# A change to a kernel

A Trainium2 kernel in raw Bass. Each change is traced through the code before it is run; then its result is given, and at the end why.

## The inputs

The reference program's inputs, by name, type and shape:

~~~text
x: float32 [8, 96, 64, 64]
L0_conv_in_proj_w: float32 [384, 96]
L0_conv_conv_w: float32 [192, 1, 4]
L0_conv_conv_b: float32 [192]
L0_conv_x_proj_w: float32 [38, 192]
L0_conv_dt_proj_w: float32 [192, 6]
L0_conv_dt_proj_b: float32 [192]
L0_conv_A_log: float32 [192, 16]
L0_conv_D: float32 [192]
L0_conv_out_proj_w: float32 [96, 192]
L0_conv_ln_gamma: float32 [96]
L0_conv_ln_beta: float32 [96]
L1_attn_Wqkv: float32 [96, 288]
L1_attn_bqkv: float32 [288]
L1_attn_Wff: float32 [96, 96]
L1_attn_bff: float32 [96]
L1_ffn_W1: float32 [384, 96]
L1_ffn_b1: float32 [384]
L1_ffn_W2: float32 [96, 384]
L1_ffn_b2: float32 [96]
~~~

## The kernel

This version passes the check below. Parts that the changes do not touch are left out, as marked.

~~~python
import numpy as np
import concourse.bass as bass
from concourse import mybir
from contextlib import ExitStack
B, C, L = 8, 96, 4096
INNER, STATE, TAPS, RANK = 192, 16, 4, 6
HEADS, HIDDEN = 6, 384
T = 512
CH = L // T
HALO = TAPS - 1
S = T + 1
LOW = 128
HIGH = INNER - LOW
NSUB = 4
QUADS = 6
QUAD = 4
# ... lines 17 to 24 left out
H = T // 2
W2 = T + H
SPIN = 256
AHEAD = 2
# ... lines 29 to 38 stand in the diff
FEED_ACT = [("hc1", 4), ("yc", 5), ("ln", 2), ("rs", 2), ("hc0", 3), ("sq", 1), ("hc2", 3)]
FEED_DVE = [("q8", 3), ("x2", 0), ("hb0", 4), ("hb2", 4), ("hb1", 4), ("h8", 4), ("yb", 5)]
OVER = 1
def build(nc, I, cols, out):
# ... lines 43 to 48 left out
    with ctx:
        def sb(name, shape, dt=f32):
            return ctx.enter_context(nc.sbuf_tensor(name, shape, dt))
# ... lines 52 to 55 left out
        LAST = B * CH - 1
# ... lines 57 to 67 left out
        def place(k):
            return (k if known(k) else k.c) % CH
        def there(k):
            return not known(k) or 0 <= k <= LAST
        def early(k):
            return not known(k) or 0 <= k <= LAST - CH
        def inside(k):
            return 0 <= k <= LAST - CH - OVER
        def later(k):
            return not known(k) or CH <= k <= LAST
        def ahead(k):
            return not known(k) or FIRST * CH <= k <= LAST
        def count(k, per, more=0):
            return k * per + more if known(k) else k.first[per] + (k.c * per + more)
        def kept(k):
            return count(k, 16, 16 * (CH + 2) + 16)
        class Progress:
            def __init__(self, name, per=1, exists=there):
                self.sem, self.per, self.exists = sem(name), per, exists
            def at(self, k, n=None):
                return count(k, self.per, LEAD * self.per + (self.per if n is None else n))
        class ByBatch(Progress):
            def at(self, k, n=None):
                return batch(k) * self.per + (LEAD * self.per + (self.per if n is None else n))
# ... lines 92 to 99 stand in the diff
        def pieces(tile, cols):
            views = {}
            for name, (rows, shape, at) in cols.items():
# ... lines 103 to 108 left out
        tx = flat[0:C, 0:CH * T].rearrange("p (k t) -> p k t", t=T)
        tn = flat[0:C + 1, CH * T:2 * CH * T].rearrange("p (k t) -> p k t", t=T)
# ... lines 111 to 138 left out
        xg = sb("xg", [128, GT])
        un = sb("un", [C, HALO + T])
# ... lines 141 to 149 stand in the diff
        D = sb("D", [128, NDBU, QUAD, T + 1])[:, :, :, 0:T]
        bc_d = nc.dram_tensor("bc_d", (2, 2, STATE, T), f32).ap()
        lo_d = nc.dram_tensor("lo_d", (2, 2, 32, QUAD, T), f32).ap()
        hi_d = nc.dram_tensor("hi_d", (2, 2, 32, 2, T), f32).ap()
        yv = sb("yv", [LOW, W2])
# ... lines 155 to 166 left out
        x1s = nc.dram_tensor("x1s", (B, C, L), f32).ap()
        ths = nc.dram_tensor("ths", (B, C, L), f32).ap()
# ... lines 169 to 178 left out
        Y, PB, G0, G1, G2, G3 = bank("Y"), bank("PB"), bank("G0"), bank("G1"), bank("G2"), bank("G3")
        w_in, w_rest, once_in, cwb_in = sem("w_in"), sem("w_rest"), sem("once_in"), sem("cwb_in")
        w_act, w_dve = sem("w_act"), sem("w_dve")
        w_conv, w_fold, w_ready = sem("w_conv"), sem("w_fold"), sem("w_ready")
# ... lines 183 to 188 left out
        b_in = [sem("b_in0"), sem("b_in1")]
        c_in = [sem("c_in0"), sem("c_in1")]
        d_in = [sem("d_in0"), sem("d_in1")]
        u_in = [sem("u_in0"), sem("u_in1")]
# ... lines 193 to 198 left out
        o_out, x1_out, th_out = sem("o_out"), sem("x1_out"), sem("th_out")
        x1_in, th_in = sem("x1_in"), sem("th_in")
        late_x, late_t = sem("late_x"), sem("late_t")
# ... lines 202 to 205 left out
        front_mm = Progress("front_mm", 4)
        z_kept = sem("z_kept")
        silued = Progress("silued", 4)
        back_mm = Progress("back_mm", 3)
        st_done = Progress("st_done")
        sp_done = Progress("sp_done", 3)
# ... lines 212 to 218 stand in the diff
        skipped = Progress("skipped")
        gated = Progress("gated", 2)
        post_mm = Progress("post_mm", 6)
        post_act = Progress("post_act", 5)
        post_ln = Progress("post_ln", 2)
        post_dve = Progress("post_dve", 3)
        x1_sum, x1_done = Progress("x1_sum"), Progress("x1_done")
        fold_mm, fold_ev = ByBatch("fold_mm", 4), ByBatch("fold_ev", 4, early)
        f_apply, last_tokens = sem("f_apply"), sem("last_tokens")
        f_x2, f_cen, f_sq, f_var = (Progress(n, 1, inside) for n in ("f_x2", "f_cen", "f_sq", "f_var"))
        f_ln, f_rs, f_q8 = (Progress(n, 1, inside) for n in ("f_ln", "f_rs", "f_q8"))
        f_up, f_h16, f_hb, f_h8 = (
            Progress("f_up", 3, inside), Progress("f_h16", 3, inside), Progress("f_hb", 3, inside),
            Progress("f_h8", 1, inside))
        f_down, f_y16, f_yb, f_out = (Progress(n, 1, inside) for n in ("f_down", "f_y16", "f_yb", "f_out"))
# ... lines 234 to 249 left out
        def freed(progress, k, n=None):
            if not progress.exists(k):
                return False
            nc.tensor.wait_ge(progress.sem, progress.at(k, n))
            return True
        def steps_to(k, s):
            return 2 if known(k) and k == 0 and s == 3 else 1
# ... lines 257 to 280 left out
        def low(buf, s):
            return buf[:, 0:QUAD, :]
# ... lines 283 to 294 left out
        def _(sp_eng):
# ... lines 296 to 347 left out
            def spill(k, w):
                done, src, spread_in = ((dl_done, dl, d_in), (du_done, du, u_in))[w]
# ... lines 350 to 366 left out
            def spread(k, w, n, dst, landed):
# ... lines 368 to 370 left out
                else:
                    sp_eng.wait_ge(sp_out[w], count(k, 48, 48))
                if n == 0:
                    sp_eng.dma_start(dst[:, 0:QUAD, :], copies(lo_d[p, w], QUAD)).then_inc(landed[0], 16)
                else:
                    sp_eng.dma_start(dst[:, QUAD:QUADS, :], copies(hi_d[p, w], 2)).then_inc(landed[1], 16)
            def spread_delta(k, n):
                sp_eng.wait_ge(exp_done.sem, exp_done.at(k - 1, (4, 6)[n] * QUAD))
# ... lines 379 to 389 stand in the diff
                return half.partition_broadcast(32)
# ... lines 391 to 397 stand in the diff
                sp_eng.wait_ge(bc_out, count(k, 16, 16))
                sp_eng.wait_ge(hc_done.sem, hc_done.at(k - 1, 5 + n))
                sp_eng.dma_start(Cs[:, n, :, :].rearrange("p w t -> p (w t)"),
                                 states(place(k) % 2, 1, n)).then_inc(c_in[n], 16)
            def load_x1(m):
                sp_eng.wait_ge(x1_out, kept(m))
                if there(m - XS):
                    sp_eng.wait_ge(o_out, kept(m - XS))
                own_wait(sp_eng)
                t = place(m) * T
                sp_eng.dma_start(xt[:, m % XS, :], x1s[batch(m), :, t:t + T]).then_inc(x1_in, 16)
            def load_th(m):
                sp_eng.wait_ge(th_out, kept(m))
# ... lines 411 to 413 left out
                sp_eng.dma_start(tn1[0:C, m % XS, :], ths[batch(m), :, t:t + T]).then_inc(th_in, 16)
            def store(m):
                sp_eng.wait_ge(f_out.sem, f_out.at(m))
# ... lines 417 to 431 stand in the diff
                    load_front(g + 2)
                if early(g - 13) and g < LAST + 2:
# ... lines 434 to 471 left out
                if known(g) and g == -AHEAD:
                    sp_eng.dma_start(kept_w[:, soon:], I["kept"][:, soon:]).then_inc(w_rest, 16)
                    sp_eng.dma_start(gx[1], xb[1]).then_inc(gx_in[2], 16)
                    sp_eng.dma_start(gx[2], xb[2]).then_inc(gx_in[3], 16)
                if known(g) and g == LAST + 1:
# ... lines 477 to 483 stand in the diff
            for m in LEFT[OVER:]:
                sp_eng.wait_ge(f_out.sem, f_out.at(m))
                t = place(m) * T
                sp_eng.dma_start(out[batch(m), :, t:t + T], x1_of(m)).then_inc(o_out, 16)
            sp_eng.wait_ge(o_out, kept(LAST))
        @block.gpsimd
        def _(pool):
            credit(nc.gpsimd, by_pool)
            def first_delta_u():
                pool.wait_ge(dl_low, 1)
                pool.wait_ge(silued.sem, silued.at(0, 2))
# ... lines 495 to 497 left out
            def delta_u(k):
# ... lines 499 to 502 left out
                pool.wait_ge(dl_done.sem, dl_done.at(k))
                pool.wait_ge(silued.sem, silued.at(k, 2))
                if there(k - 1):
                    pool.wait_ge(sp_out[1], count(k - 1, 48, 48))
                nc.gpsimd.tensor_tensor(du[:, :], dl[:, :], u[:, place(k) % 2, :], ALU.mult)\
                    .then_inc(du_done.sem, 1)
            def inputs(k, s, done=dbu_p.sem):
# ... lines 510 to 523 stand in the diff
                if k == LAST and s == QUADS - 1:
                    nc.gpsimd.tensor_tensor(R[:, s, 0:2, 0:T], R[:, s, 0:2, 1:S],
                                            Cs[:, 1, 0, :].unsqueeze(1).to_broadcast([128, 2, T]),
                                            ALU.mult).then_inc(hc_done.sem, 1)
                    return
                nc.gpsimd.tensor_tensor(shaped(R[:, s, :, 0:T], s), shaped(R[:, s, :, 1:S], s), of_states(Cs, s),
                                        ALU.mult).then_inc(hc_done.sem, 1)
            def iteration(g):
                if there(g - 1):
                    product(g - 1, 5)
                if there(g):
# ... lines 535 to 551 stand in the diff
                nc.gpsimd.tensor_tensor(x1_of(m), y16[:, :], x1_of(m), ALU.add).then_inc(f_out.sem, 1)
            for m in LEFT[:-1]:
                late_result(m)
        @block.scalar
        def _(act):
# ... lines 557 to 564 left out
            def chunk_mean(k):
                act.wait_ge(s_in, count(k, 16, 16 - 16 * FIRST * CH))
                if place(k) == 0:
                    act.wait_ge(gn_aggr.sem, gn_aggr.at(k - CH))
                i, j = place(k) // 2, 3 * (place(k) % 2)
                nc.scalar.activation(xg[:, :], xg[:, :], ACT.Identity, scale=1.0 / GT,
                                     accum_out=bsa[:, i, j + 1:j + 2]).then_inc(gn_mean.sem, 1)
            def chunk_dev(k):
                act.wait_ge(gn_mean.sem, gn_mean.at(k))
                i, j = place(k) // 2, 3 * (place(k) % 2)
                nc.scalar.activation(xg[:, :], xg[:, :], ACT.Square, scale=-1.0 * GT, bias=bsa[:, i, j + 1:j + 2],
                                     accum_out=bsa[:, i, j + 2:j + 3]).then_inc(gn_dev.sem, 1)
            def group_square(k, src, n):
# ... lines 578 to 586 left out
            def group_scale(k, src, n):
# ... lines 588 to 636 left out
            def parts(k, v, src):
# ... lines 638 to 643 left out
                nc.scalar.activation(dl[:, part(v)], src[:, 0:T - H * v], ACT.Exp).then_inc(sp_done.sem, 1)
            def softplus(k):
                act.wait_ge(sp_done.sem, sp_done.at(k, 2))
                nc.scalar.activation(dl[:, :], dl[:, :], ACT.Ln, bias=1.0).then_inc(sp_done.sem, 1)
            def put_b(k, s):
                if k == 0 and s == 1:
                    return
                h, w = LOWS[s]
                if s == 3 and place(k + 3) == 0 and later(k + 3):
# ... lines 653 to 659 stand in the diff
                nc.scalar.copy(PB[:, :], Cs[:, 1, 1, :]).then_inc(last_c, 1)
            def decay(k, s, q):
                j = QUAD * s + q
                if q == 0:
                    act.wait_ge(d_in[0 if s in LOWS else 1], count(k, 16, 16))
                act.wait_ge(scanned.sem, scanned.at(k, j + 1 - NDA))
# ... lines 666 to 668 left out
            def square(k, n, src):
                act.wait_ge(post_mm.sem, post_mm.at(k, 1 + 2 * n))
                act.wait_ge(post_mm.sem, post_mm.at(k, 2) if n else post_mm.at(k - 1, 4))
                nc.scalar.activation(sq[:, :], src[0:C, :], ACT.Square).then_inc(post_act.sem, 1)
            def inv_ln(k, n, src):
                act.wait_ge(post_mm.sem, post_mm.at(k, 2 + 2 * n))
                act.wait_ge(post_dve.sem, post_dve.at(k, 1) if n else post_dve.at(k - 1, 2))
                nc.scalar.activation(rs[:, :], src[0:C, :], ACT.Ln, bias=epsn[0:C, :]).then_inc(post_ln.sem, 1)
            def inv_std(k, n):
                act.wait_ge(post_ln.sem, post_ln.at(k, n + 1))
                nc.scalar.activation(rs[:, :], rs[:, :], ACT.Exp, scale=-0.5).then_inc(post_act.sem, 1)
# ... lines 680 to 707 left out
            def square_x2(m, src):
                act.wait_ge(f_cen.sem, f_cen.at(m))
                act.wait_ge(f_var.sem, f_var.at(m - 1))
                nc.scalar.activation(fsq[:, :], src[0:C, :], ACT.Square).then_inc(f_sq.sem, 1)
            def inv_ln_x2(m, src):
                act.wait_ge(f_var.sem, f_var.at(m))
                act.wait_ge(f_q8.sem, f_q8.at(m - 1))
                nc.scalar.activation(frs[:, :], src[0:C, :], ACT.Ln, bias=epsn[0:C, :]).then_inc(f_ln.sem, 1)
# ... lines 716 to 718 left out
            def hidden(m, n, src):
                act.wait_ge(f_up.sem, f_up.at(m, n + 1))
                act.wait_ge(f_h8.sem, f_h8.at(rounded(m)))
                nc.scalar.copy(h16_of(m)[:, n, :], src[:, :]).then_inc(f_h16.sem, 1)
# ... lines 723 to 726 left out
            def hidden_round(m):
                act.wait_ge(f_hb.sem, f_hb.at(m))
                act.wait_ge(f_down.sem, f_down.at(m - 1))
                own_wait(nc.scalar)
                nc.scalar.activation(h8[:, :, :], h16[:, :, :], ACT.Relu, saturate=False).then_inc(f_h8.sem, 1)
            def result(m, src):
                act.wait_ge(f_x2.sem, f_x2.at(m))
                nc.scalar.copy(x1_of(m), src[0:C, :]).then_inc(f_out.sem, 1)
            def output(m, src):
                act.wait_ge(f_down.sem, f_down.at(m))
                used = f_x2 if m - 1 <= LAST - 12 else f_out
                act.wait_ge(used.sem, used.at(m - 1))
                nc.scalar.copy(y16[:, :], src[0:C, :]).then_inc(f_y16.sem, 1)
            def output_bias(m):
                act.wait_ge(f_y16.sem, f_y16.at(m))
                nc.scalar.activation(y16[:, :], y16[:, :], ACT.Identity, bias=b2q[:, :]).then_inc(f_yb.sem, 1)
# ... lines 743 to 865 stand in the diff
                for h in range(2):
                    last_square(0, h, DA[h])
                token_copy(k - 1, G0)
                for h in range(2):
                    last_ln(0, h, (G3, Y)[h])
# ... lines 871 to 933 left out
        def _(dve):
# ... lines 935 to 983 left out
            dve.wait_ge(w_ready, 1)
            def aggregate(k):
                if known(k) and k < FIRST * CH:
                    return
                dve.wait_ge(gn_dev.sem, gn_dev.at(k + CH - 1))
                dve.wait_ge(gn_act.sem, gn_act.at(k - CH))
                own_wait(nc.vector)
                nc.vector.bn_aggr(mv[:, batch(k) % FIRST, :], bsa[:, :, :]).then_inc(gn_aggr.sem, 1)
            def inputs(k, s):
                dve.wait_ge(scanned.sem, scanned.at(k, QUAD * (s + 1 - NDBU)))
                if k == 0 and s == 1:
# ... lines 995 to 1020 stand in the diff
                nc.vector.tensor_tensor_scan(R[:, s, q, 1:S], DA[j % NDA][:, :], D[:, s % NDBU, q, :], before,
                                             ALU.mult, ALU.add).then_inc(scanned.sem, 1)
# ... lines 1023 to 1035 left out
            def gate(k, v):
                dve.wait_ge(summed.sem, summed.at(k, 4 + 2 * v))
                dve.wait_ge(post_mm.sem, post_mm.at(k - 1, 1))
                nc.vector.tensor_tensor(yv[:, part(v)], Y[:, 0:T - H * v], z[:, k % ZS, part(v)], ALU.mult).then_inc(gated.sem, 1)
            def scale_out(k, o):
                dve.wait_ge(post_act.sem, post_act.at(k, 2))
                nc.vector.scalar_tensor_tensor(out=o[0:C, :], in0=o[0:C, :], scalar=gam, in1=rs[:, :],
                                               op0=ALU.mult, op1=ALU.mult).then_inc(post_dve.sem, 1)
# ... lines 1044 to 1064 left out
            def gram(k, o):
# ... lines 1066 to 1072 left out
            def fold(k, n, o):
# ... lines 1074 to 1081 left out
                else:
                    if there(k - CH - 1):
                        dve.wait_ge(f_x2.sem, f_x2.at(k - CH - 1))
                    nc.vector.tensor_copy(MT[:, batch(k) % 2, :, :], both).then_inc(fold_ev.sem, 1)
            def norm_x2(m, o):
                dve.wait_ge(f_rs.sem, f_rs.at(m))
                dve.wait_ge(f_up.sem, f_up.at(m - 1))
                own_wait(nc.vector)
                nc.vector.tensor_tensor(q8[:, :], o[0:C, :], frs[:, :], ALU.mult, saturate=False).then_inc(f_q8.sem, 1)
            def result(m, o):
                dve.wait_ge(f_x2.sem, f_x2.at(m))
                dve.wait_ge(f_yb.sem, f_yb.at(m))
                nc.vector.tensor_tensor(x1_of(m), o[0:C, :], y16[:, :], ALU.add).then_inc(f_out.sem, 1)
# ... lines 1095 to 1159 stand in the diff
                gate(k, 0)
                dve.wait_ge(last_c, 1)
                dve.wait_ge(scanned.sem, scanned.at(k))
                nc.vector.tensor_tensor(R[:, 5, 2:4, 0:T], R[:, 5, 2:4, 1:S],
                                        PB[:, :].unsqueeze(1).to_broadcast([128, 2, T]), ALU.mult).then_inc(last_product, 1)
                token_norm(k - 1, G0)
                result(m - 2, G2)
                gate(k, 1)
                for h in range(2):
# ... lines 1169 to 1176 stand in the diff
                for h in range(2):
                    last_copy(h, DA[h])
                norm_x2(m, G2)
                gram(k, G1)
                for n in range(1, 5):
                    fold(LEFT[OVER], n, DA[1])
# ... lines 1183 to 1217 left out
        def _(pe):
# ... lines 1219 to 1227 left out
            def group_centre(k, o):
                pe.wait_ge(gn_aggr.sem, gn_aggr.at(k))
                mean = mv[:, batch(k) % FIRST, 0:1]
                one(o[:, 0:1], off_group, mean)
                one(o[0:C, 1:2], of_group, mean).then_inc(gn_mm.sem, 1)
# ... lines 1233 to 1243 left out
            def conv(k, v, o, taps=range(TAPS)):
# ... lines 1245 to 1255 left out
            def z_proj(k, v, o, to=0):
                if v == 0:
                    last = one(o[:, :], wz[:, 0:LOW], un[:, HALO:])
                else:
                    for rows, cs in halves():
                        last = one(o[rows, to:to + H], wz[:, LOW:LOW + HIGH], un[:, HALO + cs.start:HALO + cs.stop])
                last.then_inc(front_mm.sem, 1)
# ... lines 1263 to 1269 left out
            def dt_proj(k, v, o):
# ... lines 1271 to 1279 left out
            def sum_states(k, s):
# ... lines 1281 to 1293 left out
            def add_skip(k, v):
# ... lines 1295 to 1331 left out
            def centre(k, o):
                pe.wait_ge(x1_done.sem, x1_done.at(k))
                one(o[0:C, :], cen, x1[:, :]).then_inc(post_mm.sem, 1)
# ... lines 1335 to 1339 left out
            def gram(k, o):
# ... lines 1341 to 1347 left out
            def fold(k, n, o):
# ... lines 1349 to 1362 left out
            def landed(m):
                if early(m):
# ... lines 1365 to 1372 stand in the diff
                        pe.wait_ge(half_dve[h], 3)
                        pe.wait_ge(half_mm[h], 3)
# ... lines 1375 to 1377 left out
            def centre_tokens(m, o):
                if place(m) == 0:
                    pe.wait_ge(fold_ev.sem, fold_ev.at(m))
# ... lines 1381 to 1387 left out
            def x2_plain(m, o):
                mm(o[0:C, :], ident, x1_of(m), start=False, stop=False)
# ... lines 1390 to 1410 left out
            def iteration(g):
                if g == 0:
                    pe.wait_ge(w_ready, 1)
# ... lines 1414 to 1438 stand in the diff
                    x_proj(g + 1, G3)
                if inside(g - 11):
                    ((place(g - 10) == 0 and freed(fold_ev, g - 10, 4)) or freed(silued, g + 1))
# ... lines 1442 to 1455 stand in the diff
                    (freed(f_y16, g - 11) or (place(g - 10) == 0 and freed(fold_ev, g - 10, 4))
                     or freed(silued, g + 1))
                    out_proj(g - 1, G1)
                if inside(g - 10):
# ... lines 1460 to 1521 stand in the diff
                if there(g + 2):
                    ((place(g - 9) == 0 and freed(fold_ev, g - 9, 3)) or freed(f_h16, g - 10, 3)
# ... lines 1524 to 1530 stand in the diff
                x2_sum(m - 2, G2)
                add_skip(k, 1)
                sum_states(k, 4)
                sum_states(k, 5)
                pe.wait_ge(scanned.sem, scanned.at(k))
# ... lines 1536 to 1573 left out
            def beginning():
# ... lines 1575 to 1577 left out
                z_proj(0, 1, DA[1])
                pe.wait_ge(w_rest, 16)
                x_proj(0, G0)
                dt_proj(0, 0, G3)
                dt_proj(0, 1, G0)
                one(PB[0:C + 1, 0:2 * C].rearrange("p (v c) -> p v c", c=C), wfT, idcen).then_inc(w_fold, 1)
# ... lines 1584 to 1591 stand in the diff
            def late_apply(m):
                landed(m)
                pe.wait_ge(f_x2.sem, f_x2.at(m - 1))
                one(LATE_APPLY[0:C, :], MT[:, batch(m) % 2, 0, :], tokens_of(m)).then_inc(f_apply, 1)
                if m == LEFT[0]:
                    down(m - 1, G3)
# ... lines 1598 to 1614 left out
def kernel(x, L0_conv_in_proj_w, L0_conv_conv_w, L0_conv_conv_b, L0_conv_x_proj_w, L0_conv_dt_proj_w,
# ... lines 1616 to 1641 left out
    same = (row[:, None] // 4 == row[None, :] // 4) / 4.0
# ... lines 1643 to 1671 left out
    kept = {
# ... lines 1673 to 1690 left out
        whole, where, at = np.zeros((128, width), np.float32), {}, 0
# ... lines 1692 to 1712 left out
~~~

## The check

Each version is built for the chip and then run in the instruction-level simulator with its race detector on. The run must end, and the outputs must be finite and agree with the reference within bounds. A version can fail by a data race, a semaphore race, a deadlock, NaN or inf, wrong values, a read of memory that it has not written, or a refusal by the build. The simulator fills memory that was never written with NaN and refuses most reads of bytes that still belong to an earlier tile.

## Change 1, to the kernel above

~~~diff
--- before.py
+++ after.py
@@ -29,10 +29,10 @@
 ON = 5
 LOWS = {0: (0, 0), 1: (0, 1), 2: (1, 0), 3: (1, 1)}
 HIGHS = {4: 0, 5: 1}
-FRONT = (4, 1, 3, 2)
+FRONT = (3, 1, 4, 2)
 BY_DVE = {0: 1, 1: 2, 3: 3}
-BY_POOL = {2: 1, 4: 2, 5: 4}
-SHARED, BY_BOTH = 5, 4
+BY_POOL = {2: 1, 3: 2, 4: 3, 5: 4}
+SPLIT = {3: 240}
 NDBU = 3
 NDA = 2
 FEED_PE = [("apply", 0), ("up1", 4), ("down", 5), ("var", 2), ("up0", 3), ("up2", 3), ("cen", 1)]
@@ -92,8 +92,9 @@
         class Ahead(Progress):
             def at(self, k):
                 return count(k, 1, LEAD + 1 - FIRST * CH)
-        R = sb("R", [128, QUADS, QUAD, S])
-        flat = R[:, :, :, :].rearrange("p s q t -> p (s q t)")
+        rows_of_R = sb("R", [128, QUADS, QUAD, S + 3])
+        R = rows_of_R[:, :, :, 0:S]
+        flat = rows_of_R[:, :, :, :].rearrange("p s q t -> p (s q t)")
         gx = [flat[:, n * ROW:(n + 1) * ROW].rearrange("p (k t) -> p k t", t=T) for n in range(FIRST)]
         stage = flat[:, FIRST * ROW:QUADS * QUAD * S]
         cwb = stage[0:C, 0:1024].rearrange("p (t c) -> p t c", c=2 * LOW)
@@ -141,9 +142,9 @@
         u = sb("u", [LOW, 2, W2])
         z = sb("z", [LOW, ZS, W2])
         st = sb("st", [128, T])
-        Bs = sb("Bs", [128, 2, 2, T])
-        Cs = sb("Cs", [128, 2, 2, T])
-        dl = sb("dl", [LOW, W2])
+        Bs = sb("Bs", [128, 4 * T + 16])[:, 1:1 + 4 * T].rearrange("p (h w t) -> p h w t", h=2, w=2)
+        Cs = sb("Cs", [128, 4 * T + 16])[:, 2:2 + 4 * T].rearrange("p (h w t) -> p h w t", h=2, w=2)
+        dl = sb("dl", [LOW, W2 + 16])[:, 3:3 + W2]
         du = sb("du", [LOW, W2])
         ds = sb("ds", [128, QUADS, T])
         us = sb("us", [128, QUADS, T])
@@ -212,7 +213,7 @@
         dl_done, du_done = Progress("dl_done"), Progress("du_done")
         exp_done = Progress("exp_done", BLOCKS)
         b_put = Progress("b_put", 3)
-        dbu_d, dbu_p = Progress("dbu_d", 4), Progress("dbu_p", 4)
+        dbu_d, dbu_p = Progress("dbu_d", 3), Progress("dbu_p", 4)
         scanned = Progress("scanned", BLOCKS)
         hc_done = Progress("hc_done", QUADS)
         summed = Progress("summed", QUADS)
@@ -379,11 +380,8 @@
                 spread(k, 0, n, ds, d_in)
             def spread_du(k, n):
                 if n == 0:
-                    sp_eng.wait_ge(dbu_d.sem, dbu_d.at(k - 1, BY_DVE[3]))
-                    sp_eng.wait_ge(dbu_p.sem, dbu_p.at(k - 1, BY_POOL[2]))
-                else:
-                    sp_eng.wait_ge(dbu_d.sem, dbu_d.at(k - 1, BY_BOTH))
-                    sp_eng.wait_ge(dbu_p.sem, dbu_p.at(k - 1, BY_POOL[5]))
+                    sp_eng.wait_ge(dbu_d.sem, dbu_d.at(k - 1))
+                sp_eng.wait_ge(dbu_p.sem, dbu_p.at(k - 1, 2 + 2 * n))
                 spread(k, 1, n, us, u_in)
             def states(p, w, n):
                 half = bc_d[p, w].rearrange("(n s w) t -> n s (w t)", n=2, w=2)[n]
@@ -391,7 +389,7 @@
             def load_b(k, n):
                 sp_eng.wait_ge(bc_out, count(k, 16, 16))
                 sp_eng.wait_ge(dbu_d.sem, dbu_d.at(k - 1, 2 + n))
-                sp_eng.wait_ge(dbu_p.sem, dbu_p.at(k - 1, BY_POOL[4 + n]))
+                sp_eng.wait_ge(dbu_p.sem, dbu_p.at(k - 1, 3 + n))
                 sp_eng.dma_start(Bs[:, n, :, :].rearrange("p w t -> p (w t)"),
                                  states(place(k) % 2, 0, n)).then_inc(b_in[n], 16)
             def load_c(k, n):
@@ -417,15 +415,19 @@
                 own_wait(sp_eng)
                 t = place(m) * T
                 sp_eng.dma_start(out[batch(m), :, t:t + T], xt[:, m % XS, :]).then_inc(o_out, 16)
-            def load_late():
-                sp_eng.wait_ge(summed.sem, summed.at(LAST))
-                sp_eng.wait_ge(x1_out, kept(LAST - 1))
-                sp_eng.wait_ge(th_out, kept(LAST - 1))
-                src = slice(0, (CH - 1) * T)
-                sp_eng.dma_start(tx[:, 0:CH - 1, :], x1s[B - 1, :, src].rearrange("c (k t) -> c k t", t=T)).then_inc(late_x, 16)
-                sp_eng.dma_start(tn[0:C, 0:CH - 1, :], ths[B - 1, :, src].rearrange("c (k t) -> c k t", t=T))\
+            def late_part(k, n):
+                src = slice(place(k) * T, place(k + n) * T)
+                at = slice(place(k), place(k + n))
+                sp_eng.wait_ge(x1_out, kept(k + n - 1))
+                sp_eng.wait_ge(th_out, kept(k + n - 1))
+                sp_eng.wait_ge(summed.sem, summed.at(LAST, 2))
+                sp_eng.dma_start(tx[:, at, :], x1s[B - 1, :, src].rearrange("c (k t) -> c k t", t=T)).then_inc(late_x, 16)
+                sp_eng.wait_ge(summed.sem, summed.at(LAST, 4))
+                sp_eng.dma_start(tn[0:C, at, :], ths[B - 1, :, src].rearrange("c (k t) -> c k t", t=T))\
                     .then_inc(late_t, 16)
             def iteration(g):
+                if g == LAST + 1:
+                    late_part(LAST + 1 - CH, CH - 2)
                 if there(g) and g > 0:
                     load_c(g, 0)
                 if there(g + 2):
@@ -477,7 +479,7 @@
                     store(g - 12)
                     load_x1(g - 9)
                     load_th(g - 9)
-                    load_late()
+                    late_part(LAST - 1, 1)
                 if g > LAST + 1 and early(g - 12):
                     store(g - 12)
             iterations(sp_eng, iteration)
@@ -510,14 +512,17 @@
                 pool.wait_ge(scanned.sem, scanned.at(k, QUAD * (s + 1 - NDBU)))
                 pool.wait_ge(b_in[pair(s)], count(k, 16, 16))
                 pool.wait_ge(u_in[0 if s in LOWS else 1], count(k, 16, 16))
-                if s == SHARED:
-                    nc.gpsimd.tensor_tensor(D[:, s % NDBU, 0:2, :], us[:, QUAD:QUADS, :],
-                                            Bs[:, 1, 0, :].unsqueeze(1).to_broadcast([128, 2, T]),
-                                            ALU.mult).then_inc(done, 1)
-                    nc.gpsimd.tensor_tensor(D[:, s % NDBU, 2, :], us[:, QUAD, :], Bs[:, 1, 1, :], ALU.mult).then_inc(done, 1)
-                    return
                 nc.gpsimd.tensor_tensor(shaped(D[:, s % NDBU, :, :], s), low(us, s) if s in LOWS else high(us),
                                         of_states(Bs, s), ALU.mult).then_inc(done, 1)
+            def rest(k, s):
+                cs = slice(SPLIT[s], T)
+                h, w = LOWS[s]
+                pool.wait_ge(scanned.sem, scanned.at(k, QUAD * (s + 1 - NDBU)))
+                pool.wait_ge(b_in[h], count(k, 16, 16))
+                pool.wait_ge(u_in[0], count(k, 16, 16))
+                nc.gpsimd.tensor_tensor(D[:, s % NDBU, :, cs], us[:, 0:QUAD, cs],
+                                        Bs[:, h, w, cs].unsqueeze(1).to_broadcast([128, QUAD, T - SPLIT[s]]),
+                                        ALU.mult).then_inc(dbu_p.sem, 1)
             def product(k, s):
                 pool.wait_ge(scanned.sem, scanned.at(k, QUAD * (s + 1)))
                 pool.wait_ge(c_in[pair(s)], count(k, 16, 16))
@@ -535,17 +540,21 @@
                     if g == 0:
                         inputs(0, 1, first_quad)
                     inputs(g, 2)
+                    rest(g, 3)
                     product(g, 0)
-                    product(g, 1)
+                    inputs(g, 4)
                 if there(g + 1):
                     delta_u(g + 1)
                 if there(g):
-                    inputs(g, 4)
+                    product(g, 1)
+                    inputs(g, 5)
                     product(g, 2)
-                    inputs(g, 5)
                     product(g, 3)
                     product(g, 4)
             iterations(pool, iteration)
+            pool.wait_ge(hc_done.sem, hc_done.at(LAST))
+            pool.wait_ge(summed.sem, summed.at(LAST, 4))
+            nc.gpsimd.memset(tn[C:C + 1, 0:CH - 1, :], 1.0).then_inc(w_ready, 1)
             def late_result(m):
                 pool.wait_ge(f_yb.sem, f_yb.at(m))
                 pool.wait_ge(f_x2.sem, f_x2.at(m))
@@ -653,7 +662,8 @@
                     act.wait_ge(gn_act.sem, gn_act.at(k + 3, 4))
                 act.wait_ge(b_in[h], count(k, 16, 16))
                 act.wait_ge(dbu_d.sem, dbu_d.at(k, BY_DVE[s] - steps_to(k, s)))
-                nc.scalar.copy(PB[:, :], Bs[:, h, w, :]).then_inc(b_put.sem, steps_to(k, s))
+                n = SPLIT.get(s, T)
+                nc.scalar.copy(PB[:, 0:n], Bs[:, h, w, 0:n]).then_inc(b_put.sem, steps_to(k, s))
             def put_c():
                 act.wait_ge(c_in[1], count(LAST, 16, 16))
                 act.wait_ge(dbu_d.sem, dbu_d.at(LAST))
@@ -743,123 +753,123 @@
             def iteration(g):
                 if there(g):
                     put_b(g, 1)
+                    decay(g, 0, 1)
                 if there(g - 2):
                     inv_std(g - 2, 1)
                 if there(g):
-                    decay(g, 0, 1)
                     decay(g, 0, 2)
                 if there(g + 1) and g > 0:
                     silu(g + 1, G3[:, :], G1[:, 0:H], G2[:, :], G1[:, H:T])
-                if place(g + 3) == 0 and later(g + 3):
-                    group_square(g + 3, PB, 1)
                 if there(g):
                     decay(g, 0, 3)
                     decay(g, 1, 0)
                 if inside(g - 12):
                     result(g - 12, G0)
                 if place(g + 3) == 0 and later(g + 3):
-                    group_square(g + 3, PB, 2)
-                if there(g):
-                    decay(g, 1, 1)
+                    group_square(g + 3, PB, 1)
                 if there(g - 2):
                     token_copy(g - 2, G2)
+                if there(g):
+                    decay(g, 1, 1)
+                if place(g + 3) == 0 and later(g + 3):
+                    group_square(g + 3, PB, 2)
                 if there(g):
                     decay(g, 1, 2)
                 if there(g + 1):
                     state_rows(g + 1, G3)
                 if there(g):
                     decay(g, 1, 3)
+                if inside(g - 11):
+                    output(g - 11, G1)
                 if place(g + 3) == 0 and later(g + 3):
                     group_scale(g + 3, PB, 1)
-                if inside(g - 11):
-                    output(g - 11, G1)
                 if there(g):
                     decay(g, 2, 0)
                 if there(g + 1):
                     parts(g + 1, 0, G0)
+                    parts(g + 1, 1, G3)
                 if there(g):
                     decay(g, 2, 1)
+                    put_b(g, 3)
                 if there(g + 1):
-                    parts(g + 1, 1, G3)
                     softplus(g + 1)
                 if there(g):
                     decay(g, 2, 2)
                 if there(g - 1):
                     square(g - 1, 0, G1)
                 if there(g):
-                    put_b(g, 3)
-                if place(g + 3) == 0 and later(g + 3):
-                    group_scale(g + 3, PB, 2)
-                if ahead(g + 11):
-                    chunk_mean(g + 11)
-                if there(g):
                     decay(g, 2, 3)
-                if inside(g - 10):
-                    square_x2(g - 10, G2)
-                if there(g - 1):
-                    inv_ln(g - 1, 0, G3)
-                if there(g):
-                    decay(g, 3, 0)
-                if there(g - 1):
-                    inv_std(g - 1, 0)
-                if place(g + 3) == 0 and later(g + 3):
-                    group_scale(g + 3, PB, 3)
-                if inside(g - 10):
-                    inv_ln_x2(g - 10, G0)
                 if there(g + 2):
                     norm(g + 2)
                 if inside(g - 10):
+                    square_x2(g - 10, G2)
+                if there(g - 1):
+                    inv_ln(g - 1, 0, G3)
+                if there(g):
+                    decay(g, 3, 0)
+                if there(g - 1):
+                    inv_std(g - 1, 0)
+                if inside(g - 10):
+                    inv_ln_x2(g - 10, G0)
+                if ahead(g + 11):
+                    chunk_mean(g + 11)
+                if there(g):
+                    decay(g, 3, 1)
+                if inside(g - 10):
                     inv_std_x2(g - 10)
                 if there(g):
-                    decay(g, 3, 1)
                     decay(g, 3, 2)
                 if there(g - 1):
                     keep_x1(g - 1, G1)
+                if there(g):
+                    decay(g, 3, 3)
+                if ahead(g + 11):
+                    chunk_dev(g + 11)
+                if there(g):
+                    decay(g, 4, 0)
+                if place(g + 3) == 0 and later(g + 3):
+                    group_scale(g + 3, PB, 2)
+                if inside(g - 11):
+                    output_bias(g - 11)
+                if there(g):
+                    decay(g, 4, 1)
+                if there(g - 1):
+                    square(g - 1, 1, G0)
                 if inside(g - 10):
                     hidden(g - 10, 0, G2)
                 if there(g):
-                    decay(g, 3, 3)
+                    decay(g, 4, 2)
                 if inside(g - 10):
                     hidden_bias(g - 10, 0)
                 if there(g):
-                    decay(g, 4, 0)
-                if there(g - 1):
-                    square(g - 1, 1, G0)
-                if there(g):
-                    decay(g, 4, 1)
+                    decay(g, 4, 3)
+                if inside(g - 10):
+                    hidden(g - 10, 1, G3)
+                if there(g):
+                    decay(g, 5, 0)
                 if there(g + 1):
                     put_b(g + 1, 0)
                 if g == LAST:
                     put_c()
                 if there(g):
-                    decay(g, 4, 2)
+                    decay(g, 5, 1)
                 if there(g - 1):
                     inv_ln(g - 1, 1, G2)
-                if there(g):
-                    decay(g, 4, 3)
-                if ahead(g + 11):
-                    chunk_dev(g + 11)
-                if there(g):
-                    decay(g, 5, 0)
-                if inside(g - 10):
-                    hidden(g - 10, 1, G3)
-                if there(g):
-                    decay(g, 5, 1)
                 if inside(g - 10):
                     hidden_bias(g - 10, 1)
+                    hidden(g - 10, 2, G2)
                 if there(g):
                     decay(g, 5, 2)
                 if inside(g - 10):
-                    hidden(g - 10, 2, G2)
                     hidden_bias(g - 10, 2)
+                if place(g + 3) == 0 and later(g + 3):
+                    group_scale(g + 3, PB, 3)
                 if there(g):
                     decay(g, 5, 3)
+                if inside(g - 10):
+                    hidden_round(g - 10)
                 if there(g + 1):
                     decay(g + 1, 0, 0)
-                if inside(g - 10):
-                    hidden_round(g - 10)
-                if inside(g - 11):
-                    output_bias(g - 11)
             def ending():
                 k, m = LAST, LEFT[0] - 1
                 inv_std(k - 1, 1)
@@ -995,26 +1005,19 @@
                     return
                 dve.wait_ge(b_put.sem, b_put.at(k, BY_DVE[s]))
                 dve.wait_ge(u_in[0], count(k, 16, 16))
-                nc.vector.tensor_tensor(D[:, s % NDBU, :, :], low(us, s),
-                                        PB[:, :].unsqueeze(1).to_broadcast([128, QUAD, T]), ALU.mult)\
+                n = SPLIT.get(s, T)
+                nc.vector.tensor_tensor(D[:, s % NDBU, :, 0:n], us[:, 0:QUAD, 0:n],
+                                        PB[:, 0:n].unsqueeze(1).to_broadcast([128, QUAD, n]), ALU.mult)\
                     .then_inc(dbu_d.sem, steps_to(k, s))
-            def shared_input(k):
-                dve.wait_ge(scanned.sem, scanned.at(k, QUAD * (SHARED + 1 - NDBU)))
-                dve.wait_ge(b_put.sem, b_put.at(k, BY_DVE[3]))
-                dve.wait_ge(u_in[1], count(k, 16, 16))
-                nc.vector.tensor_tensor(D[:, SHARED % NDBU, 3, :], us[:, QUAD + 1, :], PB[:, :], ALU.mult)\
-                    .then_inc(dbu_d.sem, 1)
             def scan(k, s, q):
                 j = QUAD * s + q
-                if s == SHARED and q == 3:
-                    dve.wait_ge(dbu_d.sem, dbu_d.at(k, BY_BOTH))
                 dve.wait_ge(exp_done.sem, exp_done.at(k, j + 1))
                 if q == 0:
                     if k == 0 and s == 1:
                         dve.wait_ge(first_quad, 1)
                     elif s in BY_DVE:
                         dve.wait_ge(dbu_d.sem, dbu_d.at(k, BY_DVE[s]))
-                    else:
+                    if s in BY_POOL:
                         dve.wait_ge(dbu_p.sem, dbu_p.at(k, BY_POOL[s]))
                     dve.wait_ge(summed.sem, summed.at(k - 1, s + 1))
                 before = 0.0 if place(k) == 0 else R[:, s, q, T:S]
@@ -1095,65 +1098,65 @@
             def iteration(g):
                 if there(g):
                     scan(g, 0, 0)
+                if there(g - 1):
+                    gate(g - 1, 0)
                 if there(g - 2):
                     token_norm(g - 2, G0)
-                if there(g - 1):
-                    gate(g - 1, 0)
                 if place(g + 3) == 0 and later(g + 3):
                     aggregate(g + 3)
                 if there(g):
+                    scan(g, 0, 1)
                     inputs(g, 1)
-                    scan(g, 0, 1)
                     scan(g, 0, 2)
                 if there(g - 1):
                     gate(g - 1, 1)
+                if place(g - 10) == 0 and early(g - 10):
+                    fold(g - 10, 4, G1)
                 if there(g):
                     scan(g, 0, 3)
                     scan(g, 1, 0)
-                if place(g - 10) == 0 and early(g - 10):
-                    fold(g - 10, 4, G1)
-                if there(g):
                     scan(g, 1, 1)
                     scan(g, 1, 2)
+                if there(g - 2):
+                    gram(g - 2, G2)
+                if there(g):
                     scan(g, 1, 3)
                     scan(g, 2, 0)
                     scan(g, 2, 1)
-                if there(g - 2):
-                    gram(g - 2, G2)
                 if there(g + 1):
                     delta(g + 1, *((G3, G0) if g < 0 else (G0, G3)))
                 if there(g):
                     scan(g, 2, 2)
                     inputs(g, 3)
+                    scan(g, 2, 3)
+                if there(g - 1):
+                    scale_out(g - 1, G1)
+                if there(g):
+                    scan(g, 3, 0)
+                    scan(g, 3, 1)
                 if place(g - 9) == 0 and early(g - 9):
                     fold(g - 9, 1, G0)
                 if there(g):
-                    scan(g, 2, 3)
-                if there(g - 1):
-                    scale_out(g - 1, G1)
-                if there(g):
-                    scan(g, 3, 0)
-                    shared_input(g)
+                    scan(g, 3, 2)
+                    scan(g, 3, 3)
+                if inside(g - 10):
+                    norm_x2(g - 10, G2)
+                if there(g):
+                    scan(g, 4, 0)
                 if place(g - 9) == 0 and early(g - 9):
                     fold(g - 9, 2, G3)
-                if inside(g - 10):
-                    norm_x2(g - 10, G2)
-                if there(g):
-                    scan(g, 3, 1)
-                    scan(g, 3, 2)
-                    scan(g, 3, 3)
-                    scan(g, 4, 0)
+                if there(g):
                     scan(g, 4, 1)
                     scan(g, 4, 2)
                     scan(g, 4, 3)
                     scan(g, 5, 0)
                     scan(g, 5, 1)
-                    scan(g, 5, 2)
                 if there(g + 1):
                     inputs(g + 1, 0)
                 if place(g - 9) == 0 and early(g - 9):
                     fold(g - 9, 3, G2)
                 if there(g):
+                    scan(g, 5, 2)
                     scan(g, 5, 3)
             def ending():
                 k, m = LAST, LEFT[0] - 1
@@ -1169,8 +1172,6 @@
                     last_scale(h, DA[h])
                 for h in range(2):
                     last_add_x(h, DA[h])
-                dve.wait_ge(summed.sem, summed.at(k))
-                nc.vector.memset(tn[C:C + 1, 0:CH - 1, :], 1.0).then_inc(w_ready, 1)
                 for h in range(2):
                     last_norm(h, DA[h])
                 gram(k - 1, PB)
@@ -1365,8 +1366,8 @@
                     pe.wait_ge(th_in, kept(m))
                     pe.wait_ge(x1_in, kept(m))
                 elif m < LAST:
-                    pe.wait_ge(late_t, 16)
-                    pe.wait_ge(late_x, 16)
+                    pe.wait_ge(late_t, 32 if m == LAST - 1 else 16)
+                    pe.wait_ge(late_x, 32 if m == LAST - 1 else 16)
                     pe.wait_ge(w_ready, 2)
                 else:
                     for h in range(2):
@@ -1414,25 +1415,26 @@
                 if there(g - 1):
                     add_skip(g - 1, 1)
                 if inside(g - 12):
-                    (freed(post_dve, g - 2, 2) or freed(f_ln, g - 11)
-                     or (place(g - 10) == 0 and freed(fold_ev, g - 10, 1)) or freed(dl_done, g))
+                    (freed(post_dve, g - 2, 2) or (place(g - 10) == 0 and freed(fold_ev, g - 10, 1))
+                     or freed(f_ln, g - 11) or freed(dl_done, g))
                     x2_tokens(g - 12, G0)
                 if there(g - 1):
                     sum_states(g - 1, 4)
-                if place(g + 3) == 0 and later(g + 3):
-                    pe.wait_ge(dbu_d.sem, dbu_d.at(g, BY_DVE[1]))
-                    group_centre(g + 3, PB)
+                if inside(g - 12):
+                    x2_plain(g - 12, G0)
+                if there(g - 1):
+                    sum_states(g - 1, 5)
                 if place(g - 10) == 0 and early(g - 10):
                     freed(silued, g + 1)
                     fold(g - 10, 4, G1)
-                if there(g - 1):
-                    sum_states(g - 1, 5)
                 if inside(g - 12):
-                    x2_plain(g - 12, G0)
                     x2_feed(g - 12, G0)
                 if there(g - 2):
                     freed(silued, g + 1, 3)
                     to_tokens(g - 2, G2)
+                if place(g + 3) == 0 and later(g + 3):
+                    pe.wait_ge(dbu_d.sem, dbu_d.at(g, BY_DVE[1]))
+                    group_centre(g + 3, PB)
                 if there(g + 1):
                     if g == 0:
                         freed(dl_done, 0)
@@ -1442,14 +1444,14 @@
                     down(g - 11, G1)
                 if place(g + 3) == 0 and later(g + 3):
                     group_var(g + 3, PB)
-                if there(g + 1):
-                    (freed(f_out, g - 12) or freed(post_dve, g - 2, 2) or freed(f_ln, g - 11)
-                     or (place(g - 10) == 0 and freed(fold_ev, g - 10, 1)) or freed(dl_done, g))
-                    dt_proj(g + 1, 0, G0)
                 if there(g - 2):
                     (freed(post_act, g - 2, 5) or freed(silued, g + 1, 3))
                     gram(g - 2, G2)
                 if there(g + 1):
+                    (freed(f_out, g - 12) or freed(post_dve, g - 2, 2)
+                     or (place(g - 10) == 0 and freed(fold_ev, g - 10, 1)) or freed(f_ln, g - 11)
+                     or freed(dl_done, g))
+                    dt_proj(g + 1, 0, G0)
                     freed(st_done, g + 1)
                     dt_proj(g + 1, 1, G3)
                 if there(g - 1):
@@ -1460,62 +1462,63 @@
                     (freed(post_dve, g - 2) or freed(post_act, g - 2, 5) or freed(silued, g + 1, 3))
                     centre_tokens(g - 10, G2)
                     centre_x1(g - 10, G2)
-                if place(g - 9) == 0 and early(g - 9):
-                    freed(dl_done, g + 1)
-                    fold(g - 9, 1, G0)
                 if there(g - 1):
                     freed(dl_done, g + 1)
                     variance(g - 1, 0, G3)
                 if inside(g - 10):
-                    ((place(g - 9) == 0 and freed(fold_ev, g - 9, 1)) or freed(dl_done, g + 1))
+                    freed(dl_done, g + 1)
                     variance_x2(g - 10, G0)
+                if there(g):
+                    sum_states(g, 0)
+                    add_skip(g, 0)
                 if place(g - 9) == 0 and early(g - 9):
-                    (freed(post_ln, g - 1, 1) or freed(dl_done, g + 1))
-                    fold(g - 9, 2, G3)
+                    (freed(f_ln, g - 10) or freed(dl_done, g + 1))
+                    fold(g - 9, 1, G0)
                 if there(g - 1):
                     add_x(g - 1, G1)
+                if there(g + 2):
+                    (freed(x1_done, g - 1) or freed(f_y16, g - 11)
+                     or (place(g - 10) == 0 and freed(fold_ev, g - 10, 4)) or freed(silued, g + 1))
+                    conv(g + 2, 1, G1, (0, 1))
+                if there(g - 1):
+                    ((place(g - 9) == 0 and freed(fold_ev, g - 9, 1)) or freed(f_ln, g - 10)
+                     or freed(dl_done, g + 1))
+                    centre(g - 1, G0)
                 if inside(g - 10):
                     (freed(f_q8, g - 10) or freed(post_dve, g - 2) or freed(post_act, g - 2, 5)
                      or freed(silued, g + 1, 3))
                     up(g - 10, 0, G2)
+                if place(g - 9) == 0 and early(g - 9):
+                    (freed(post_ln, g - 1, 1) or freed(dl_done, g + 1))
+                    fold(g - 9, 2, G3)
+                if there(g + 2):
+                    conv(g + 2, 1, G1, (2, 3))
+                    z_proj(g + 2, 1, G1, H)
+                if inside(g - 10):
                     ((place(g - 9) == 0 and freed(fold_ev, g - 9, 2)) or freed(post_ln, g - 1, 1)
                      or freed(dl_done, g + 1))
                     up(g - 10, 1, G3)
                 if there(g - 1):
-                    (freed(f_ln, g - 10) or (place(g - 9) == 0 and freed(fold_ev, g - 9, 1))
-                     or freed(dl_done, g + 1))
-                    centre(g - 1, G0)
-                if there(g):
-                    sum_states(g, 0)
-                if there(g + 2):
-                    (freed(x1_done, g - 1) or freed(f_y16, g - 11)
-                     or (place(g - 10) == 0 and freed(fold_ev, g - 10, 4)) or freed(silued, g + 1))
-                    conv(g + 2, 1, G1, (0, 1))
-                if there(g - 1):
                     (freed(f_h16, g - 10, 1) or freed(f_q8, g - 10) or freed(post_dve, g - 2)
                      or freed(post_act, g - 2, 5) or freed(silued, g + 1, 3))
                     variance(g - 1, 1, G2)
-                if there(g):
-                    add_skip(g, 0)
                 if there(g + 2):
-                    conv(g + 2, 1, G1, (2, 3))
-                if there(g):
-                    sum_states(g, 1)
+                    (freed(f_h16, g - 10, 2) or (place(g - 9) == 0 and freed(fold_ev, g - 9, 2))
+                     or freed(post_ln, g - 1, 1) or freed(dl_done, g + 1))
+                    conv(g + 2, 0, G3, (0, 1))
                 if inside(g - 10):
                     (freed(post_ln, g - 1, 2) or freed(f_h16, g - 10, 1) or freed(f_q8, g - 10)
                      or freed(post_dve, g - 2) or freed(post_act, g - 2, 5) or freed(silued, g + 1, 3))
                     up(g - 10, 2, G2)
-                if there(g + 2):
-                    (freed(f_h16, g - 10, 2) or (place(g - 9) == 0 and freed(fold_ev, g - 9, 2))
-                     or freed(post_ln, g - 1, 1) or freed(dl_done, g + 1))
-                    conv(g + 2, 0, G3, (0, 1))
+                if there(g):
+                    sum_states(g, 1)
                 if place(g - 9) == 0 and early(g - 9):
                     (freed(f_h16, g - 10, 3) or freed(post_ln, g - 1, 2) or freed(f_h16, g - 10, 1)
                      or freed(f_q8, g - 10) or freed(post_dve, g - 2) or freed(post_act, g - 2, 5)
                      or freed(silued, g + 1, 3))
                     fold(g - 9, 3, G2)
                 if there(g + 2):
-                    z_proj(g + 2, 1, G1, H)
+                    conv(g + 2, 0, G3, (2, 3))
                 if there(g):
                     sum_states(g, 2)
                     sum_states(g, 3)
@@ -1524,7 +1527,6 @@
                      or freed(post_ln, g - 1, 2) or freed(f_h16, g - 10, 1) or freed(f_q8, g - 10)
                      or freed(post_dve, g - 2) or freed(post_act, g - 2, 5))
                     z_proj(g + 2, 0, G2)
-                    conv(g + 2, 0, G3, (2, 3))
             def ending():
                 k, m = LAST, LEFT[0] - 1
                 pe.wait_ge(f_h16.sem, f_h16.at(m - 1, 3))
@@ -1584,8 +1586,8 @@
                 conv(1, 1, G1)
                 pe.wait_ge(z_kept, 2)
                 z_proj(1, 1, DA[1])
+                conv(1, 0, G2)
                 z_proj(1, 0, DA[0])
-                conv(1, 0, G2)
             beginning()
             iterations(pe, iteration, 0, LAST + 1)
             ending()
~~~

### Trace

1. The hunks in diff order.
 - Constants: FRONT reordered; SHARED and BY_BOTH replaced by SPLIT = {3: 240}; BY_POOL gains 3.
 - R gets row pitch S+3 = 516; `flat` now covers the padded rows.
 - Bs, Cs and dl become offset views of padded tensors.
 - dbu_d per chunk goes from 4 to 3.
 - SP waits of spread_du and load_b change.
 - load_late becomes two late_part calls on late_x and late_t.
 - Pool gains rest(k, 3), a new order, and the memset of tn row C with the second w_ready.
 - ACT: put_b shortened, order changed.
 - DVE: inputs split, shared_input removed, memset removed, order changed.
 - PE: landed() waits 16 or 32, order and freed chains changed; z_proj/conv swap in beginning.

2. R. Rows are 516 words, 24 rows, 12384 words. tx is words 0 to 4095: 4095 // 516 = 7, so rows 0 to 7, s = 0 and 1. tn starts at 4096, in row 7, and ends at 8191, row 15, so s = 1, 2, 3. Both stay inside the tensor. R is the slice 0:S, and every printed scan and product addresses it through that view. Closed.

3. Offset views. Bs starts one word in, Cs two, dl three. The lengths 4T and W2 fit in 4T+16 and W2+16. fp32 at any 4-byte multiple meets the operand-start rule in the Trainium skill's SBUF page. Growth is 24·3·4 + 3·64 = 480 bytes per partition; the total cannot be formed.

4. D for s = 3. Is every column written? DVE writes 0:240, pool `cs = slice(SPLIT[s], T)` writes 240:512. Both wait for `scanned` at QUAD·(3+1-3) = 4, the end of s = 0 in slot 0. The scan with q = 0 now waits on dbu_d at BY_DVE[3] = 3 and, through the separate `if`, on dbu_p at BY_POOL[3] = 2. Pool issues 2, 3, 4, 5 in that order, so count 2 is rest. PB 0:240 is written by put_b and only 0:240 is read. Closed.

5. Counts on chunk 0. s = 1 comes from first_quad and does not count in dbu_d. s = 0 gives 1, s = 3 steps by 2, total 3 = per. put_b(0, 3) waits for 3-2 = 1. A middle chunk gives 1, 2, 3. Pool gives 4 per chunk in either case. Closed.

6. Refill of us and Bs. spread_du(k, 0) overwrites rows 0:4, read by DVE (dbu_d complete) and by pool s = 2, 3 (dbu_p 2). n = 1 overwrites 4:6, read by s = 4, 5 (dbu_p 4). load_b half 0 waits for dbu_d 2 and dbu_p 3, covering s = 0, 1, 4; half 1 waits for 3 and 4. ACT's reads of Bs precede the matching dbu_d through b_put. Closed for the printed mapping.

7. Pool order. rest(g, 3) needs scanned 4; product 0 needs 4; inputs 4 needs 8; delta_u needs dl_done(g+1); product 1 needs 8; inputs 5 needs 12. Can delta_u block a scan that delta needs? DVE issues delta(g+1) before scan(2, 2), and D for s = 2, 3, 4 is already filled by then. ACT's softplus comes before decay(2, 2). No cycle there.

8. PB use. PE puts group_centre after to_tokens, still waiting for dbu_d at BY_DVE[1] = 2. ACT keeps the sequence square 1, square 2, scale 1, put_b(g, 3), scale 2, scale 3, with the gn_act wait at 4 still in put_b. token_copy(g-2) depends on to_tokens, issued before group_centre. Closed.

9. PE banks in a middle trip. G1's conv taps 0 and 1 follow x1_done; centre into G0 follows f_ln or fold 1; G3 goes fold 2, up 1, conv; G2 goes up 0, variance, up 2, fold 3, z_proj. The printed freed chains name the last reader each time. DVE issues fold 1 before norm_x2 and fold 2 after scan(4, 0), in PE's bank order. No cycle seen.

10. Memset on pool. It writes row 96 of tn, words 4096 to 7679, s = 1 to 3, after summed(LAST, 4) and its own hc_done. Those states are summed by then, and partition 96 is disjoint from tn[0:C]. w_ready reaches 2 well after the ≥ 1 waits, which PE passes before its first sum. Closed.

11. The data side of late_part. LAST = 63. Trip 64 starts with late_part(56, 6), chunks 56 to 61. tx needs summed 2 (s = 0, 1); tn needs summed 4. The destinations agree with step 2. The wait for kept(61) needs stores whose lines are left out; token_copy(61) belongs to ACT's trip 63, so nothing printed blocks it.

12. The semaphore side. The first call adds 16 to late_x and 16 to late_t. The second, late_part(62, 1), adds 16 more to each on the same semaphores. PE waits `pe.wait_ge(late_t, 32 if m == LAST - 1 else 16)`. Does anything force the first pair to land before the second is issued? Among the SP lines between are store(52), load_x1(55), load_th(55); late_part then waits for x1_out, th_out kept(62) and summed. Those name stores and sums, none names late_x or late_t. PE's first late wait is for m = 56 in the late part, and x1_out or th_out of chunk 62 do not come from it.

13. Can the value 16 be reached otherwise? The Trainium skill's DMA page states that a DMA's engines each post their own increments, and that two DMAs in flight sharing one semaphore let a wait pass before the first has fully landed. With HWDGE, if k < 16 the remaining 16-k are posted at once. The second transfer of 96 partitions uses 16 engines, so with both in flight 15 increments of the first plus one of the second could meet 16. The same queue does not order completion. Before the change one DMA fed each semaphore and the only wait was 16; that guard is gone.

14. Could another line close it? own_wait stands in load_x1, and its body is left out; its printed uses on vector and scalar do not name late_x. x1_in is also a running counter, with loads possibly close together, so tolerance of same-queue increments cannot be excluded. The printed lines still show no SP wait on late_x or late_t.

15. Weighing. The operand, count, bank and buffer checks close. The one open place is the wait for 16 on late_x and late_t, which increments of two DMAs could meet if both are in flight. The forecast is a semaphore race found at that wait; the remaining doubt is the unseen own_wait.

Verdict before the run: it fails with a semaphore race (chance of passing: 42 in 100).

### Result

The version passed the check. It also gave the right result on a Trainium2 chip.

## Why change 1 passed

A near version failed with a data race:

~~~text
RaceCondition: Serialization hazard (Pool instruction with Q7 core 6 writing SBUF partitions 96-111 then Pool instruction with Q7 core 0 writing SBUF partitions 96-111): the earlier instruction is Pool instruction #711 and engine Pool is only synchronized with Pool instructions through #709 when the current instruction issues; two Q7 cores both reading, or both writing, the same 16 SBUF partitions at the same time can corrupt data and hang the Pool engine (seen on trn2 hardware). Make the Pool engine wait for the earlier instruction's completion before it issues the current one.
Earlier instruction:
[cut]
~~~

From that version to this one:

~~~diff
--- before.py
+++ after.py
@@ -553,4 +553,5 @@
                     product(g, 4)
             iterations(pool, iteration)
+            pool.wait_ge(hc_done.sem, hc_done.at(LAST))
             pool.wait_ge(summed.sem, summed.at(LAST, 4))
             nc.gpsimd.memset(tn[C:C + 1, 0:CH - 1, :], 1.0).then_inc(w_ready, 1)
~~~

The riskiest place is the ones row of `tn`, whose memset moves from the vector engine to Pool. `nc.gpsimd.memset(tn[C:C + 1, 0:CH - 1, :], 1.0)` starts at partition 96, and Q7 cores are counted from the operand's start, so core 0 writes there. The products before it start at partition 0 on 128 partitions, where core 6 owns 96 to 111. The message gives the rule: two cores both reading, or both writing, the same 16 partitions at once can corrupt data and hang Pool, so here, as the message puts it, Pool is to wait for the earlier instruction.

`pool.wait_ge(summed.sem, summed.at(LAST, 4))` proves only that four groups of states are summed. `product(g, 4)` and, in the next trip, `product(g - 1, 5)` come later. The near version had only that wait. Its message puts Pool at #709 while #711 is outstanding; #711 is likely `product(63, 5)` and #709 likely `product(63, 3)`.

`pool.wait_ge(hc_done.sem, hc_done.at(LAST))` waits for all six product increments of the last chunk, since each adds 1 and `QUADS` is 6. Before the change `nc.vector.memset` did this write, so no Q7 cores met. The data was never the issue: the row covers words 4096 to 7679, rows 7 to 14 of R, groups 1 to 3, while the last product works in group 5.

The trace in hindsight. Steps 12 to 15 turned a concern into the forecast. They read the wait `late_t, 32 if m == LAST - 1 else 16` as a race the checker would report, from the DMA page's warning about two transfers sharing one semaphore. Step 14 did note that `x1_in` is a running counter, but step 15 named only the unseen `own_wait` as doubt. Both `x1_in` and `th_in` are running counts fed by successive SP loads and waited on at `kept(m)` in the kernel that passes, and that idiom should have lowered the forecast of a race. The passing version does have the shared count: the checker accepted it and one chip result was right.

Step 7 was wrong that D for `s = 3` is already filled when the vector engine issues `delta(g + 1)`: its columns 0 to 239 come from `inputs(g, 3)`, which that engine issues after `scan(g, 2, 2)`. That write waits for nothing from `delta_u`, so no cycle follows.

Step 10 named "its own hc_done" but gave only reasons about the data, summed states and a row disjoint from `tn[0:C]`, which are true but do not explain that wait. It assumed bytes decide the matter and never mapped Q7 cores to partition 96. The start partition `C` = 96, against products on 128 partitions, showed why that wait was needed.

To carry over. When a write moves to Pool and starts at another partition than the Pool instructions before it, map the Q7 cores from each operand's start and find a Pool wait that covers the last earlier instruction, even where the bytes are disjoint.
